# A change to a kernel

A Trainium2 kernel in raw Bass for eight cores. Each change is traced through the code before it is run; then its result is given, and at the end why.

## The inputs

From the reference program:

~~~python
kernel_name = 'mk_seq_preln_d1_jaxref_2048_5c7816'
def setup_inputs(seed: int = 0):
    np.random.seed(seed)
    _w = jnp.asarray
    def _L0_attn_setup():
        import jax, jax.numpy as jnp
        import numpy as np
        B, S, H = (2, 2048, 2048)
        NH, HD = (16, H // 16)
        WINDOW = 1024
        THETA = 10000.0
        EPS = 1e-06
        def rmsnorm(x, w):
            var = jnp.mean(jnp.square(x), axis=-1, keepdims=True)
            return x * jax.lax.rsqrt(var + EPS) * w
        def rope(x, cos, sin):
            d2 = x.shape[-1] // 2
            x1, x2 = (x[..., :d2], x[..., d2:])
            c = cos[None, :, None, :]
            s = sin[None, :, None, :]
            return jnp.concatenate([x1 * c - x2 * s, x2 * c + x1 * s], axis=-1)
        key = jax.random.key(seed)
        k1, k2, k3 = jax.random.split(key, 3)
        sc = 1.0 / np.sqrt(H)
        return {'hidden_states': jax.random.normal(k1, (B, S, H), dtype=jnp.float32), 'Wqkv': jax.random.normal(k2, (H, 3 * H), dtype=jnp.float32) * sc, 'q_norm_w': jnp.ones((H,), dtype=jnp.float32), 'k_norm_w': jnp.ones((H,), dtype=jnp.float32), 'Wo': jax.random.normal(k3, (H, H), dtype=jnp.float32) * sc}
    _L0_attn_in = _L0_attn_setup()
    def _L0_ffn_setup():
        import jax, jax.numpy as jnp
        import numpy as np
        def ternary_quantize(t, threshold, scale):
            return jnp.where(t > threshold, scale, jnp.where(t < -threshold, -scale, 0.0)).astype(t.dtype)
        key = jax.random.key(seed)
        k1, k2, k3 = jax.random.split(key, 3)
        B, S, D = (4, 4096, 2048)
        x = jax.random.normal(k1, (B, S, D), dtype=jnp.float32)
        weight = jax.random.normal(k2, (D, D), dtype=jnp.float32) * 0.02
        rram_variation = jax.random.normal(k3, (D, D), dtype=jnp.float32) * 0.05
        return {'x': x, 'weight': weight, 'rram_variation': rram_variation}
    _L0_ffn_in = _L0_ffn_setup()
    _d = {
        "L0_attn_hidden_states": _L0_attn_in["hidden_states"],
        "L0_attn_Wqkv": _L0_attn_in["Wqkv"],
        "L0_attn_q_norm_w": _L0_attn_in["q_norm_w"],
        "L0_attn_k_norm_w": _L0_attn_in["k_norm_w"],
        "L0_attn_Wo": _L0_attn_in["Wo"],
        "L0_ffn_weight": _L0_ffn_in["weight"],
        "L0_ffn_rram_variation": _L0_ffn_in["rram_variation"],
    }
    _x0 = _d["L0_attn_hidden_states"]
    _d["L0_attn_hidden_states"] = jax.random.normal(jax.random.fold_in(jax.random.key(seed), 1), (1, 8192, 2048), dtype=_x0.dtype)
    del _x0
    return _d
~~~

## The kernel

This version passes the check below. Parts that the changes do not touch are left out, as marked.

~~~python
import numpy as np
import ml_dtypes
import concourse.bass as bass
import concourse.mybir as mybir
from concourse.bass_utils import run_bass_kernel_spmd
F32 = mybir.dt.float32
BF16 = mybir.dt.bfloat16
AF = mybir.ActivationFunctionType
ALU = mybir.AluOpType
bfdt = ml_dtypes.bfloat16
NCORES = 8
S, D = 8192, 2048
NH = 16
NT = 16
NQ = 8
LN_EPS = 1e-5
RMS_EPS = 1e-6
THETA = 10000.0
NEG = -1e30
V0, Q0, K0, V1, V2, V3, END = 0, 16, 48, 112, 128, 144, 160
BLOCKS = ([(8, V0, Q0)] + [(c, Q0 + 8 * c, Q0 + 8 * (c + 1)) for c in range(4)]
          + [(4 + c, K0 + 16 * c, K0 + 16 * (c + 1)) for c in range(4)]
          + [(9, V1, V2), (10, V2, V3), (11, V3, END)])
HEADS = [12, 13, 14, 15, 0, 1, 2, 3, 4, 5, 6, 7, 8, 9, 10, 11]
POS = {h: p for p, h in enumerate(HEADS)}
VLAG = 1
NSTEP = NH * NQ
NFF = 64
NFF_B = 44
NFF_K = 52
LATE_LOAD_AT = {V1 + 18: 28, V1 + 20: 29, V1 + 23: 30, V1 + 25: 31}
LATE_STORE_AT = {V1 + 19: 13, V1 + 24: 14, V1 + 29: 15}
FF_LATE = {3: 52, 4: 53, 5: 54, 6: 55, 8: 56, 9: 57, 10: 58, 11: 59, 13: 60, 14: 61, 15: 62, 16: 63}
FF_AT = {}
ROPEQ_AT = {}
def plan():
    slots = []
    for c in range(4):
        slots += [Q0 + 8 * c + o for o in ((1, 3, 5, 7) if c % 2 == 0 else (2, 4, 6))]
    for p in range(NH):
        ROPEQ_AT[53 + 36 * p // 15] = p
    for g in range(53, 96):
        if g not in ROPEQ_AT:
            slots += [g] * (2 if g in (91, 93, 95) else 1)
    slots += [97, 98, 100, 102, 103, 105, 107, 108]
    assert len(slots) == NFF_K and sum(g < 96 for g in slots) == NFF_B
    for u, g in enumerate(slots):
        FF_AT.setdefault(g, []).append(u)
plan()
def build_nc():
    nc = bass.Bass("TRN2", target_bir_lowering=False)
    x_d = nc.dram_tensor("x_all", [NT * 128, D], F32, kind="ExternalInput").ap()
    wqkv_d = nc.dram_tensor("wqkv", [12, 128, 8192], F32, kind="ExternalInput").ap()
    wo_d = nc.dram_tensor("wo", [4, 128, 8192], F32, kind="ExternalInput").ap()
    wfT_d = nc.dram_tensor("wfT", [4, 128, 8192], F32, kind="ExternalInput").ap()
    rrT_d = nc.dram_tensor("rrT", [4, 128, 8192], F32, kind="ExternalInput").ap()
    qkw_d = nc.dram_tensor("qkw", [128, 2 * NH], F32, kind="ExternalInput").ap()
    cos_d = nc.dram_tensor("cosT", [128, 2048], F32, kind="ExternalInput").ap()
    sin_d = nc.dram_tensor("sinT", [128, 2048], F32, kind="ExternalInput").ap()
    role_d = nc.dram_tensor("role", [1, 1], mybir.dt.int32, kind="ExternalInput").ap()
    mask_d = nc.dram_tensor("mask", [128, 1280], BF16, kind="ExternalInput").ap()
    y_d = nc.dram_tensor("y", [NQ * 128, D], F32, kind="ExternalOutput").ap()
    vhbm = nc.dram_tensor("vhbm", [3, 128, 8192], BF16, kind="Internal").ap()
    qhbm = nc.dram_tensor("qhbm", [NH, 128, 1024], BF16, kind="Internal").ap()
    ffhbm = nc.dram_tensor("ffhbm", [4, 128, 8192], BF16, kind="Internal").ap()
    ident_dram = nc.inline_tensor(np.eye(128, dtype=bfdt), name="ident_c")
    ones_dram = nc.inline_tensor(np.ones((128, 128), dtype=bfdt), name="ones_c")
    bias_np = np.tile(np.array([LN_EPS, RMS_EPS, 128.0 * RMS_EPS], dtype=np.float32)[None, :], (128, 1))
    bias_dram = nc.inline_tensor(bias_np, name="bias_c")
    def sb(name, shape, dtype):
        return nc.alloc_sbuf_tensor(name, shape, dtype).ap()
    RA = sb("RA", [128, 32768], BF16)
    RB = sb("RB", [128, 32768], BF16)
    RC = sb("RC", [128, 16384], BF16)
    RW = sb("RW", [128, 16384], BF16)
    stg = sb("stg", [128, 4096], BF16)
    sq = sb("sq", [128, 1024], F32)
    tmp = sb("tmp", [128, 1024], BF16)
    ident = sb("ident", [128, 128], BF16)
    ones = sb("ones", [128, 128], BF16)
    qkw = sb("qkw_s", [128, 2 * NH], F32)
    bias = sb("bias", [128, 3], F32)
    bnst = sb("bnst", [128, 48], F32)
# ... lines 84 to 90 left out
    thr = sb("thr", [128, 4], F32)
    role = sb("role_s", [1, 1], mybir.dt.int32)
    ps = nc.alloc_psum_tensor("ps", [128, 4096], F32).ap()
    psb = ps.bitcast(BF16)
# ... lines 95 to 97 left out
    RA32, RB32, RC32, RW32 = (r.bitcast(F32) for r in (RA, RB, RC, RW))
    stg32 = stg.bitcast(F32)
    def xslot(t):
        return RB32[:, 2048 * (t % 4):2048 * (t % 4 + 1)]
    def xln(t):
        return RB[:, 16384 + 2048 * (t % 2):16384 + 2048 * (t % 2 + 1)]
    def xlnT(d, tok, n):
        return RA[:, 2048 * d + tok:2048 * d + tok + n]
    def rows(region, width, off, stride, n, m):
        return bass.AP(region.tensor, off, [[width, 128], [stride, n], [1, m]])
    def bank(b):
        return ps[:, 512 * b:512 * (b + 1)]
    def bankb(b, n):
        return psb[:, 1024 * b:1024 * b + n]
    def wslot(b):
        return RW[:, 8192 * (b % 2):8192 * (b % 2 + 1)]
    def kT(h, tok, n):
        return RB[:, 2048 * h + tok:2048 * h + tok + n]
    def qT(p, tok, n):
        return RC[:, 1024 * p + tok:1024 * p + tok + n]
    def vstg(n):
        return stg[:, 512 * (n % 4):512 * (n % 4 + 1)]
    QACC = [3, 4]
    KACC = [6, 7, 3, 4]
    ONESB = [5, 5, 5, 6, 7, 5]
    q_hl = [RB[:, 16384 + 512 * i:16384 + 512 * (i + 1)] for i in range(4)]
    q_root = [RB32[:, 8192 + 512 * i:8192 + 512 * (i + 1)] for i in range(2)]
    q_rawc, q_raws = RB32[:, 9216:10240], RB32[:, 10240:11264]
    q_cos, q_sin = RB[:, 22528:23552], RB[:, 23552:24576]
    k_hl = ([tmp[:, 512 * i:512 * (i + 1)] for i in range(2)] + [sq.bitcast(BF16)[:, 1024 + 512 * i:1536 + 512 * i] for i in range(2)]
            + [stg[:, 2048 + 512 * i:2048 + 512 * (i + 1)] for i in range(4)])
    k_rawc, k_raws = RC32[:, 4096:6144], RC32[:, 6144:8192]
    k_cos, k_sin = RC[:, 4096:6144], RC[:, 6144:8192]
    def sqs(n):
        return sq[:, 512 * (n % 2):512 * (n % 2 + 1)]
    def fw(k):
        if k < NFF_B // 2:
            return RB32[:, 12288 + 1024 * (k % 2):12288 + 1024 * (k % 2 + 1)]
        return RC32[:, 4096 + 1024 * (k % 2):4096 + 1024 * (k % 2 + 1)]
    def fr(k):
        if k < NFF_B // 2:
            return RB32[:, 14336 + 1024 * (k % 2):14336 + 1024 * (k % 2 + 1)]
        return RC32[:, 6144 + 1024 * (k % 2):6144 + 1024 * (k % 2 + 1)]
    def fo(u):
        if u >= NFF_K:
            return stg[:, 2048 + 512 * (u % 4):2048 + 512 * (u % 4 + 1)]
        return stg[:, 512 * (u % 8):512 * (u % 8 + 1)]
    mask_first, mask_last, mask_all = RW[:, 0:128], RW[:, 128:256], RW[:, 256:1280]
    def sm(n):
        c = 4672 + 1152 * (n % 2)
        return RW32[:, c:c + 1152]
    sqb = sq.bitcast(BF16)
    def prob(n):
        if n % 3 == 2:
            return sqb[:, 0:1152]
        return RW[:, 13952 + 1152 * (n % 3):13952 + 1152 * (n % 3 + 1)]
    def pT(n):
        return stg[:, 1152 * (n % 2):1152 * (n % 2 + 1)]
    VBASE = [0, 8192, 24576]
    def vtile(h, t):
        c, o = h // 4, 128 * (h % 4)
        if c == 3:
            return RC[:, 8192 + 512 * t + o:8192 + 512 * t + o + 128]
        return RA[:, VBASE[c] + 512 * t + o:VBASE[c] + 512 * t + o + 128]
    def scores(n):
        return ps[:, 0:1152] if n % 2 == 0 else ps[:, 1408:2560]
    WOB = [24576, 0, 8192, 16384]
    def x2(j, c0, n):
        return RA32[:, 2048 * j + c0:2048 * j + c0 + n]
    def xq(j):
        return stg[:, 2048 * (j % 2):2048 * (j % 2 + 1)]
    def ffw(c, d):
        if c < 2:
            return RW[:, 8192 * c + 512 * d:8192 * c + 512 * (d + 1)]
        return RB[:, 8192 * (c - 2) + 512 * d:8192 * (c - 2) + 512 * (d + 1)]
    def sem(name):
        return nc.alloc_semaphore(name)
    c_in = [sem(f"c_in{i}") for i in range(5)]
    x_in = [sem(f"x_in{i}") for i in range(4)]
    ln_bn, ln_aggr, ln_std, ln_rcp, ln_rs, ln_out = (sem(n) for n in ("ln_bn", "ln_aggr", "ln_std", "ln_rcp", "ln_rs", "ln_out"))
    xt6_pe, xt7_pe, xt6_out, xt7_out = (sem(n) for n in ("xt6_pe", "xt7_pe", "xt6_out", "xt7_out"))
    w_in = [[sem(f"w_in{s}{k}") for k in range(4)] for s in range(2)]
    pj_mm, pj_free = sem("pj_mm"), sem("pj_free")
    v0_spill = [sem(f"v0_spill{i}") for i in range(4)]
    v_spill = [sem(f"v_spill{i}") for i in range(4)]
    rms_acc, hl_out, ones_mm, rms_std, tab = (sem(n) for n in ("rms_acc", "hl_out", "ones_mm", "rms_std", "tab"))
    rms_rcp = sem("rms_rcp")
    qtab_in = [sem("qtab_in0"), sem("qtab_in1")]
    ktab_in = [sem(f"ktab_in{i}") for i in range(4)]
    q_rope, k_rope = sem("q_rope"), sem("k_rope")
    q_spill = [sem("q_spill0"), sem("q_spill1")]
    rope_t, rope_m = sem("rope_t"), sem("rope_m")
    fw_in = [sem(f"fw_in{i}") for i in range(2)]
    fr_in = [sem(f"fr_in{i}") for i in range(2)]
    ff_gt, ff_lt, ff_out = sem("ff_gt"), sem("ff_lt"), sem("ff_out")
    ff_spill = [sem(f"ff_spill{i}") for i in range(2)]
    mask_in = sem("mask_in")
    q_back = [sem(f"q_back{i}") for i in range(2)]
    v_back = [sem(f"v_back{i}") for i in range(3)]
    s_mm, s_max, p_exp, p_rcp, p_out = (sem(n) for n in ("s_mm", "s_max", "p_exp", "p_rcp", "p_out"))
    t5_pe, t6_pe, t5_out, t6_out, pv_mm, o_out = (sem(n) for n in ("t5_pe", "t6_pe", "t5_out", "t6_out", "pv_mm", "o_out"))
    wo_in = [sem(f"wo_in{i}") for i in range(4)]
    xr_in = [sem(f"xr_in{i}") for i in range(8)]
    ff_back = [sem(f"ff_back{i}") for i in range(4)]
    wo_mm, x2_out, l2_bn, l2_aggr, l2_std, l2_thr, l2_gt, xq_out = (
        sem(n) for n in ("wo_mm", "x2_out", "l2_bn", "l2_aggr", "l2_std", "l2_thr", "l2_gt", "xq_out"))
    xq5_pe, xq6_pe, xqT_out, ff_mm, y_res = (sem(n) for n in ("xq5_pe", "xq6_pe", "xqT_out", "ff_mm", "y_res"))
    y_out = [sem("y_out0"), sem("y_out1")]
    with nc.Block() as block:
        @block.sync
        def _(e):
            e.dma_start(out=bias[:], in_=bias_dram.ap()).then_inc(c_in[0], 16)
            e.dma_start(out=xslot(0), in_=x_d[0:128, :]).then_inc(x_in[0], 16)
            e.dma_start(out=ident[:], in_=ident_dram.ap()).then_inc(c_in[1], 16)
            e.dma_start(out=xslot(1), in_=x_d[128:256, :]).then_inc(x_in[1], 16)
            e.dma_start(out=ones[:], in_=ones_dram.ap()).then_inc(c_in[2], 16)
            e.dma_start(out=qkw[:], in_=qkw_d).then_inc(c_in[3], 16)
            e.dma_start(out=role[:], in_=role_d).then_inc(c_in[4], 16)
            e.wait_ge(w_in[0][2], 16)
            for t in range(2, NT):
                if t >= 4:
                    e.wait_ge(ln_out, t - 3)
                e.dma_start(out=xslot(t), in_=x_d[128 * t:128 * (t + 1), :]).then_inc(x_in[t % 4], 16)
            def ff_load(k):
                c, i = divmod(k, 8)
                if k >= 2:
                    e.wait_ge(ff_out, 2 * k - 2)
                e.dma_start(out=fw(k), in_=wfT_d[c][:, 1024 * i:1024 * (i + 1)]).then_inc(fw_in[k % 2], 16)
                e.dma_start(out=fr(k), in_=rrT_d[c][:, 1024 * i:1024 * (i + 1)]).then_inc(fr_in[k % 2], 16)
            def ff_store(q, half):
                e.wait_ge(ff_out, 4 * q + 4)
                e.dma_start(out=ffhbm[q // 4][:, 2048 * (q % 4):2048 * (q % 4 + 1)],
                            in_=stg[:, 2048 * half:2048 * (half + 1)]).then_inc(ff_spill[q % 2], 16)
            ff_load(0)
            ff_load(1)
            e.wait_ge(xt7_pe, NT)
            e.dma_start(out=q_rawc, in_=cos_d[:, 1024:2048]).then_inc(qtab_in[0], 16)
            e.dma_start(out=q_raws, in_=sin_d[:, 1024:2048]).then_inc(qtab_in[1], 16)
            for g in range(Q0, V1):
                for u in FF_AT.get(g, []):
                    if u % 2 and u // 2 + 2 < NFF_K // 2:
                        if u // 2 + 2 == NFF_B // 2:
                            e.wait_ge(q_spill[1], 16 * 8)
                        ff_load(u // 2 + 2)
                    if u % 4 == 3:
                        ff_store(u // 4, u // 4 % 2)
                if g in ROPEQ_AT:
                    p = ROPEQ_AT[g]
                    if p >= 4:
                        e.wait_ge(q_rope, p + 1)
                        e.dma_start(out=qhbm[p], in_=qT(p, 0, 1024)).then_inc(q_spill[p // 8], 16)
            e.wait_ge(ff_out, NFF_K)
            for g in range(V1, V3):
                c, t = 1 + (g - V1) // 16, g % 16
                e.wait_ge(pj_free, g + 1)
                e.dma_start(out=vhbm[c][:, 512 * t:512 * (t + 1)], in_=vstg(g)).then_inc(v_spill[g % 4], 16)
                if g < V1 + 4:
                    s = slice(512 * t, 512 * (t + 1))
                    e.dma_start(out=k_rawc[:, s], in_=cos_d[:, s]).then_inc(ktab_in[t], 16)
                    e.dma_start(out=k_raws[:, s], in_=sin_d[:, s]).then_inc(ktab_in[t], 16)
                if g == V1 + 15:
                    e.wait_ge(tab, 12)
                    ff_load(NFF_K // 2)
                    ff_load(NFF_K // 2 + 1)
                if g in LATE_LOAD_AT:
                    ff_load(LATE_LOAD_AT[g])
                if g in LATE_STORE_AT:
                    ff_store(LATE_STORE_AT[g], 1)
            e.wait_ge(pj_mm, V3)
            e.dma_start(out=RW[:, 0:1280], in_=mask_d).then_inc(mask_in, 16)
            e.wait_ge(k_rope, 32)
            e.dma_start(out=rows(RC, 16384, 4096, 1024, 4, 1024),
                        in_=bass.AP(qhbm.tensor, 4 * 131072, [[1024, 128], [131072, 4], [1, 1024]])).then_inc(q_back[0], 16)
            e.wait_ge(pj_mm, END)
            for i in range(4):
                e.wait_ge(v0_spill[i], 16 * 4)
                e.wait_ge(v_spill[i], 16 * 8)
            for c, n in ((0, 4), (1, 18)):
                e.wait_ge(pv_mm, n)
                e.dma_start(out=RA[:, VBASE[c]:VBASE[c] + 8192], in_=vhbm[c]).then_inc(v_back[c], 16)
            e.wait_ge(pv_mm, 32)
            e.dma_start(out=rows(RC, 16384, 8192, 1024, 8, 1024),
                        in_=bass.AP(qhbm.tensor, 8 * 131072, [[1024, 128], [131072, 8], [1, 1024]])).then_inc(q_back[1], 16)
            e.wait_ge(pv_mm, 48)
            e.dma_start(out=RA[:, VBASE[2]:VBASE[2] + 8192], in_=vhbm[2]).then_inc(v_back[2], 16)
            for j in (4, 5):
                e.dma_start(out=x2(j, 0, 2048), in_=x_d[1024 + 128 * j:1152 + 128 * j, :]).then_inc(xr_in[j], 16)
            for c, j0 in ((0, 0), (1, 2), (2, 6)):
                e.wait_ge(pv_mm, 64 + 32 * c)
                for j in (j0, j0 + 1):
                    e.dma_start(out=x2(j, 0, 2048), in_=x_d[1024 + 128 * j:1152 + 128 * j, :]).then_inc(xr_in[j], 16)
            for i in range(2):
                e.wait_ge(ff_spill[i], 16 * 8)
            e.dma_start(out=RW[:, 0:8192], in_=ffhbm[0]).then_inc(ff_back[0], 16)
            e.dma_start(out=RW[:, 8192:16384], in_=ffhbm[1]).then_inc(ff_back[1], 16)
            e.wait_ge(wo_mm, 32)
            e.dma_start(out=RB[:, 0:8192], in_=ffhbm[2]).then_inc(ff_back[2], 16)
            e.dma_start(out=RB[:, 8192:16384], in_=ffhbm[3]).then_inc(ff_back[3], 16)
            for n in range(32):
                c, j = divmod(n, NQ)
                e.wait_ge(y_res, n + 1)
                e.dma_start(out=y_d[128 * j:128 * (j + 1), 512 * c:512 * (c + 1)],
                            in_=sq[:, 512 * (n % 2):512 * (n % 2 + 1)]).then_inc(y_out[n % 2], 16)
            e.wait_ge(y_out[0], 16 * 16)
            e.wait_ge(y_out[1], 16 * 16)
        @block.gpsimd
        def _(e):
            def w_load(b):
                c, g0, g1 = BLOCKS[b]
                if b >= 2:
                    e.wait_ge(pj_mm, BLOCKS[b - 2][2] + (6 if b == 9 else 0))
                for k in range(4):
                    e.dma_start(out=wslot(b)[:, 2048 * k:2048 * (k + 1)],
                                in_=wqkv_d[c][:, 2048 * k:2048 * (k + 1)]).then_inc(w_in[b % 2][k], 16)
            w_load(0)
            for t in range(NT):
                if t == 10:
                    e.wait_ge(ln_out, 13)
                    w_load(1)
                e.wait_ge(pj_free, t + 1)
                e.dma_start(out=vhbm[0][:, 512 * t:512 * (t + 1)], in_=vstg(t)).then_inc(v0_spill[t % 4], 16)
            for b in range(2, 12):
                w_load(b)
            def wo_load(c, k):
                e.dma_start(out=RB[:, WOB[c] + 2048 * k:WOB[c] + 2048 * (k + 1)],
                            in_=wo_d[c][:, 2048 * k:2048 * (k + 1)]).then_inc(wo_in[c], 16)
            for n in range(NSTEP):
                e.wait_ge(p_rcp, n + 1)
                e.tensor_scalar(out=prob(n), in0=prob(n), scalar1=rinv[:, n % 2:n % 2 + 1], scalar2=1.0, op0=ALU.mult,
                                op1=ALU.mult).then_inc(p_out, 1)
                if n >= 36 and n % 32 in (4, 8, 12, 16):
                    c = n // 32 - 1
                    e.wait_ge(s_mm, 32 * (c + 1))
                    wo_load(c, n % 32 // 4 - 1)
                if n in (106, 114, 122):
                    k = (n - 106) // 8
                    e.wait_ge(s_mm, 8 * (13 + k))
                    wo_load(3, k)
            e.wait_ge(s_mm, NSTEP)
            wo_load(3, 3)
        @block.tensor
        def _(e):
            e.wait_ge(c_in[1], 16)
            def w_wait(b, k):
                e.wait_ge(w_in[b % 2][k], 16 * (b // 2 + 1))
            def bank_free(g):
                if g >= 3:
                    e.wait_ge(pj_free, g - 2)
            def v_group(b, g, t):
                bank_free(g)
                for d in range(16):
                    if t == 0 and d % 4 == 0:
                        w_wait(b, d // 4)
                    m = e.matmul(bank(g % 3), xlnT(d, 128 * t, 128), wslot(b)[:, 512 * d:512 * (d + 1)],
                                 start=(d == 0), stop=(d == 15))
                m.then_inc(pj_mm, 1)
            def qk_group(b, g, hh, tok, first):
                bank_free(g)
                for d in range(16):
                    if first and d % 4 == 0:
                        w_wait(b, d // 4)
                    m = e.matmul(bank(g % 3), wslot(b)[:, 512 * d + 128 * hh:512 * d + 128 * (hh + 1)],
                                 xlnT(d, tok, 512), start=(d == 0), stop=(d == 15))
                m.then_inc(pj_mm, 1)
            def sum_rows(n, hl):
                if n == 0:
                    e.wait_ge(c_in[2], 16)
                e.wait_ge(hl_out, 2 * (n + 1))
                if n in (1, 2):
                    e.wait_ge(rms_std, n)
                if n == 5:
                    e.wait_ge(rms_std, 3)
                e.matmul(bank(ONESB[n]), ones[:], hl[0], start=True, stop=False)
                e.matmul(bank(ONESB[n]), ones[:], hl[1], start=False, stop=True).then_inc(ones_mm, 1)
            e.wait_ge(c_in[4], 16)
            has_halo = e.value_load(role[0:1, 0:1])
            for t in range(NT + VLAG):
                if t < NT:
                    e.wait_ge(ln_out, t + 1)
                    for d in range(16):
                        if d == 0 and t >= 1:
                            e.wait_ge(xt6_out, t)
                        if d == 8 and t >= 1:
                            e.wait_ge(xt7_out, t)
                        m = e.transpose(psb[:, 6144 + 128 * d:6144 + 128 * (d + 1)], xln(t)[:, 128 * d:128 * (d + 1)], ident[:])
                        if d == 7:
                            m.then_inc(xt6_pe, 1)
                    m.then_inc(xt7_pe, 1)
                if t >= VLAG:
                    e.wait_ge(xt6_out, t - VLAG + 1)
                    e.wait_ge(xt7_out, t - VLAG + 1)
                    v_group(0, t - VLAG, t - VLAG)
            for c in range(4):
                for hh in range(4):
                    for g in range(2):
                        qk_group(1 + c, Q0 + 8 * c + 2 * hh + g, hh, 1024 + 512 * g, hh == 0 and g == 0)
            for c in range(4):
                for hh in range(4):
                    for g in range(4):
                        n = K0 + 16 * c + 4 * hh + g
                        qk_group(5 + c, n, hh, 512 * g, hh == 0 and g == 0)
                        if n == 49:
                            sum_rows(0, q_hl[0:2])
                        if n == 51:
                            sum_rows(1, q_hl[2:4])
            for c in range(3):
                for t in range(NT):
                    n = V1 + 16 * c + t
                    v_group(9 + c, n, t)
                    if n in (115, 117, 119, 121):
                        g = (n - 115) // 2
                        sum_rows(2 + g, k_hl[2 * g:2 * g + 2])
            def q_ap(n):
                p, j = divmod(n, NQ)
                return qT(p, 128 * j, 128)
            def s_part(n, base, k0, k1, halo):
                p, j = divmod(n, NQ)
                cut = min(max(NQ - j, k0), k1) if not halo else k0
                masked = [(0, mask_first)] if k0 == 0 and cut == 0 else []
# ... lines 417 to 427 left out
            def s_wide(n, halo):
                p, j = divmod(n, NQ)
                if j == 0:
                    e.wait_ge(k_rope, 2 * (p + 1))
                if n == 32:
                    e.wait_ge(q_back[0], 16)
                if n == 64:
                    e.wait_ge(q_back[1], 16)
                base, l0 = (0, 0) if n % 2 == 0 else (1408, 1)
                s_part(n, base, l0, l0 + 4, halo)
                s_part(n, base, l0 + 4, l0 + 8, halo)
            def s_last(n, halo):
                if n % 2 == 0:
                    s_part(n, 0, 8, 9, halo).then_inc(s_mm, 1)
                else:
                    s_part(n, 1408, 0, 1, halo).then_inc(s_mm, 1)
            e.wait_ge(mask_in, 16)
            e.wait_ge(pj_free, END)
            def wo_part(n, p0, p1):
                j, c = divmod(n, 4)
                for p in range(p0, p1):
                    h = HEADS[p]
                    m = e.matmul(bank(n % 4), qT(p, 128 * j, 128), RB[:, WOB[c] + 512 * h:WOB[c] + 512 * (h + 1)],
                                 start=(p == 0), stop=(p == NH - 1))
                if p1 == NH:
                    m.then_inc(wo_mm, 1)
# ... lines 454 to 501 left out
            def xq_T(j):
                e.wait_ge(xq_out, j + 1)
                if j >= 1:
                    e.wait_ge(xqT_out, 2 * j)
                for d in range(16):
                    m = e.transpose(psb[:, 5120 + 128 * d:5120 + 128 * (d + 1)], xq(j)[:, 128 * d:128 * (d + 1)], ident[:])
                    if d == 7:
                        m.then_inc(xq5_pe, 1)
                m.then_inc(xq6_pe, 1)
            for j in range(NQ):
# ... lines 512 to 515 left out
                for c in range(4):
# ... lines 517 to 519 left out
                    if n >= 4:
                        e.wait_ge(x2_out, n - 3)
                    wo_part(n, NH - 1 if n < 3 else 0, NH)
                    if j >= 1 and c == 2:
                        xq_T(j - 1)
            for c in range(4):
                for j in range(NQ):
# ... lines 527 to 531 left out
                    if n < 4:
                        e.wait_ge(x2_out, 29 + n)
                    else:
                        e.wait_ge(y_res, n - 3)
                    for d in range(16):
# ... lines 537 to 541 left out
        def _(e):
            e.wait_ge(c_in[0], 16)
            def v_evac(g):
                e.wait_ge(pj_mm, g + 1)
                if g < Q0 and g >= 4:
                    e.wait_ge(v0_spill[g % 4], 16 * (g // 4))
                if g == V1:
                    e.wait_ge(ff_spill[0], 16 * 7)
                if V1 + 4 <= g < V3:
                    e.wait_ge(v_spill[g % 4], 16 * ((g - V1) // 4))
                dst = vstg(g) if g < V3 else RC[:, 8192 + 512 * (g - V3):8192 + 512 * (g - V3 + 1)]
                e.copy(dst, bank(g % 3)).then_inc(pj_free, 1)
            for t in range(NT + VLAG + 1):
                if t < NT:
                    e.wait_ge(ln_aggr, t + 1)
                    e.activation(out=std[:, t % 2:t % 2 + 1], in_=mv[:, 2 * (t % 2) + 1:2 * (t % 2) + 2], func=AF.Sqrt,
                                 bias=LN_EPS).then_inc(ln_std, 1)
                if 1 <= t <= NT:
                    e.wait_ge(xt7_pe, t)
                    e.copy(rows(RA, 32768, 2048 * 8 + 128 * (t - 1), 2048, 8, 128),
                           bankb(7, 1024)).then_inc(xt7_out, 1)
                if t < NT:
                    e.wait_ge(ln_rs, t + 1)
                    if t >= 2:
                        e.wait_ge(xt7_pe, t - 1)
                    e.activation(out=xln(t), in_=xslot(t), func=AF.Identity, scale=rs[:, t % 2:t % 2 + 1],
                                 bias=nmr[:, t % 2:t % 2 + 1]).then_inc(ln_out, 1)
                if t >= VLAG + 1:
                    v_evac(t - VLAG - 1)
            def rms_root(n, dst, scale, b):
                e.wait_ge(ones_mm, n + 1)
                e.activation(out=dst, in_=bank(ONESB[n]), func=AF.Sqrt, scale=scale, bias=b).then_inc(rms_std, 1)
            e.wait_ge(c_in[3], 16)
            for g in range(Q0, V1):
                k = g - Q0
                if g < K0:
                    h, tg = k // 2, k % 2
                    dst, wcol = qT(POS[h], 512 * tg, 512), qkw[:, h:h + 1]
                else:
                    h, tg = (g - K0) // 4, (g - K0) % 4
                    dst, wcol = kT(h, 512 * tg, 512), qkw[:, NH + h:NH + h + 1]
                e.wait_ge(pj_mm, g + 1)
                if g == K0 + 32:
                    e.wait_ge(ones_mm, 2)
                if g == K0 + 36:
                    e.wait_ge(tab, 4)
                if g == K0 + 44:
                    e.wait_ge(q_rope, NH)
                if g == K0 + 48:
                    e.wait_ge(ff_out, NFF_B)
                e.activation(out=dst, in_=bank(g % 3), func=AF.Identity, scale=wcol)
                if k >= 2:
# ... lines 594 to 597 left out
                if g == 52:
                    rms_root(1, q_root[1], 1.0 / 16.0, 128.0 * RMS_EPS)
            for g in range(V1, END):
                if g == V3:
                    e.wait_ge(ff_out, NFF)
                v_evac(g)
                if g in (116, 118, 120, 122):
                    n = (g - 116) // 2
                    if n == 0:
                        e.wait_ge(rms_acc, 96)
                    if n >= 2:
                        e.wait_ge(tab, 4 + 2 * (n - 1))
                    rms_root(2 + n, sqs(n), 1.0 / 2048.0, RMS_EPS)
            for i in range(NSTEP + 4):
                n = i - 3
                if 0 <= n < NSTEP:
                    e.wait_ge(t6_pe, n + 1)
                    if n >= 2:
                        e.wait_ge(pv_mm, n - 1)
                    e.copy(pT(n)[:, 640:1152], bankb(6, 512)).then_inc(t6_out, 1)
                if i < NSTEP:
                    e.wait_ge(s_max, i + 1)
                    if i >= 3:
                        e.wait_ge(t6_pe, i - 2)
                    if i >= 4:
                        e.wait_ge(p_rcp, i - 3)
                    e.activation(out=prob(i), in_=sm(i), func=AF.Exp, scale=-1.0, bias=negm[:, i % 4:i % 4 + 1],
                                 accum_out=rowsum[:, i % 4:i % 4 + 1]).then_inc(p_exp, 1)
                if i >= 7 and i % 4 == 3:
                    qd = (i - 7) // 4
                    p = qd // 2
# ... lines 629 to 639 left out
        def _(e):
            for t in range(NT + 1):
                if t < NT:
                    e.wait_ge(x_in[t % 4], 16 * (t // 4 + 1))
                    b0 = 24 * (t % 2)
# ... lines 645 to 651 left out
                if t >= 1:
                    e.wait_ge(xt6_pe, t)
                    e.tensor_copy(out=rows(RA, 32768, 128 * (t - 1), 2048, 8, 128), in_=bankb(6, 1024)).then_inc(xt6_out, 1)
                if t < NT:
                    r, m = rs[:, t % 2:t % 2 + 1], mv[:, 2 * (t % 2):2 * (t % 2) + 1]
                    e.wait_ge(ln_std, t + 1)
                    if t >= 2:
                        e.wait_ge(ln_out, t - 1)
                    e.reciprocal(r, std[:, t % 2:t % 2 + 1]).then_inc(ln_rcp, 1)
                    e.wait_ge(ln_rcp, t + 1)
                    e.scalar_tensor_tensor(nmr[:, t % 2:t % 2 + 1], m, -1.0, r, ALU.mult, ALU.mult).then_inc(ln_rs, 1)
            def ff_unit(u):
                k, c = u // 2, slice(512 * (u % 2), 512 * (u % 2 + 1))
                e.wait_ge(fw_in[k % 2], 16 * (k // 2 + 1))
                if u >= 1:
                    e.wait_ge(ff_out, u)
                t = tmp if u < NFF_K else sq.bitcast(BF16)
                e.tensor_single_scalar(t[:, 0:512], fw(k)[:, c], 0.2, ALU.is_gt).then_inc(ff_gt, 1)
                e.wait_ge(ff_gt, u + 1)
                e.scalar_tensor_tensor(t[:, 512:1024], fw(k)[:, c], -0.2, t[:, 0:512], ALU.is_lt, ALU.subtract).then_inc(ff_lt, 1)
                e.wait_ge(fr_in[k % 2], 16 * (k // 2 + 1))
                e.wait_ge(ff_lt, u + 1)
                if u == 0:
                    for i in range(4):
                        e.wait_ge(v0_spill[i], 16 * 4)
                if u % 4 == 0 and u > NFF_K:
                    e.wait_ge(ff_spill[(u // 4 - 1) % 2], 16 * ((u // 4 - 1) // 2 + 1))
                elif u % 4 == 0 and u >= 8:
                    e.wait_ge(ff_spill[u // 4 % 2], 16 * (u // 8))
                e.scalar_tensor_tensor(fo(u), fr(k)[:, c], 1.0 / 0.6, t[:, 512:1024], ALU.mult, ALU.subtract).then_inc(ff_out, 1)
            def split(n, acc, hl):
                e.tensor_copy(out=hl[0], in_=bank(acc)).then_inc(hl_out, 1)
                e.wait_ge(hl_out, 2 * n + 1)
                e.tensor_sub(hl[1], bank(acc), hl[0]).then_inc(hl_out, 1)
            def tables(n, r, rawc, raws, cosr, sinr):
                e.wait_ge(rms_std, n + 1)
                e.reciprocal(r, r).then_inc(rms_rcp, 1)
                e.wait_ge(rms_rcp, n + 1)
                e.tensor_mul(cosr, rawc, r).then_inc(tab, 1)
                e.tensor_mul(sinr, raws, r).then_inc(tab, 1)
            def rope(k, z, cosr, sinr, done):
                e.tensor_mul(tmp[64:128, :], z[0:64, :], sinr[0:64, :]).then_inc(rope_t, 1)
                e.tensor_mul(tmp[0:64, :], z[64:128, :], sinr[64:128, :]).then_inc(rope_t, 1)
                e.wait_ge(rope_t, 2 * k + 2)
                e.tensor_mul(z, z, cosr).then_inc(rope_m, 1)
                e.wait_ge(rope_m, k + 1)
                e.tensor_add(z, z, tmp[:]).then_inc(done, 1)
            nrope = nff = 0
            for g in range(Q0, V1):
                k = g - Q0
                acc = bank(QACC[k % 2]) if g < K0 else bank(KACC[(g - K0) % 4])
                if g == K0:
                    e.wait_ge(rms_acc, 32)
# ... lines 705 to 708 left out
                if k < 2 or 0 <= g - K0 < 4:
                    e.tensor_copy(out=acc, in_=sqs(k)).then_inc(rms_acc, 1)
                else:
                    e.wait_ge(rms_acc, k - 1)
                    e.tensor_add(acc, acc, sqs(k)).then_inc(rms_acc, 1)
                if g in (50, 52):
                    n = (g - 50) // 2
                    e.wait_ge(qtab_in[0], 16)
                    e.wait_ge(qtab_in[1], 16)
                    c = slice(512 * n, 512 * (n + 1))
                    tables(n, q_root[n], q_rawc[:, c], q_raws[:, c], q_cos[:, c], q_sin[:, c])
                if g in ROPEQ_AT:
                    p = ROPEQ_AT[g]
                    if p == 0:
                        e.wait_ge(tab, 4)
                    else:
                        e.wait_ge(q_rope, p)
                    e.wait_ge(ff_out, nff)
                    rope(p, qT(p, 0, 1024), q_cos, q_sin, q_rope)
                    nrope = p + 1
                for u in FF_AT.get(g, []):
                    if nrope:
                        e.wait_ge(q_rope, nrope)
                    nff = u + 1
                    ff_unit(u)
            def k_table(n):
                c = slice(512 * n, 512 * (n + 1))
                e.wait_ge(ktab_in[n], 32)
                tables(2 + n, sqs(n), k_rawc[:, c], k_raws[:, c], k_cos[:, c], k_sin[:, c])
            e.wait_ge(rms_acc, 96)
            e.wait_ge(ff_out, NFF_K)
            split(2, KACC[0], k_hl[0:2])
            split(3, KACC[1], k_hl[2:4])
            e.wait_ge(ff_spill[1], 16 * 6)
            split(4, KACC[2], k_hl[4:6])
            split(5, KACC[3], k_hl[6:8])
            e.wait_ge(q_spill[0], 16 * 4)
            for n in range(4):
                k_table(n)
            e.wait_ge(tab, 12)
            for k in range(32):
                p, half = divmod(k, 2)
                z = kT(HEADS[p], 1024 * half, 1024)
                c = slice(1024 * half, 1024 * (half + 1))
                if k >= 1:
                    e.wait_ge(k_rope, k)
                else:
                    e.wait_ge(q_rope, NH)
                rope(16 + k, z, k_cos[:, c], k_sin[:, c], k_rope)
                if k in FF_LATE:
                    ff_unit(FF_LATE[k])
            for i in range(NSTEP + 3):
                if i < NSTEP:
# ... lines 762 to 805 left out
            for n in range(32):
                c, j = divmod(n, NQ)
                e.wait_ge(ff_mm, n + 1)
                if n >= 2:
                    e.wait_ge(y_out[n % 2], 16 * (n // 2))
                e.scalar_tensor_tensor(sq[:, 512 * (n % 2):512 * (n % 2 + 1)], bank(n % 4), -0.3, x2(j, 512 * c, 512),
                                       ALU.mult, ALU.add).then_inc(y_res, 1)
    return nc
_NC_CACHE = {}
def kernel(L0_attn_hidden_states, L0_attn_Wqkv, L0_attn_q_norm_w, L0_attn_k_norm_w,
           L0_attn_Wo, L0_ffn_weight, L0_ffn_rram_variation):
    X = np.ascontiguousarray(np.asarray(L0_attn_hidden_states, dtype=np.float32)
                             .reshape(S, D))
    def blocks(w):
        n = w.shape[1] // 512
        return np.ascontiguousarray(w.reshape(16, 128, n, 512).transpose(2, 1, 0, 3).reshape(n, 128, 8192))
# ... lines 822 to 826 left out
    kw = np.asarray(L0_attn_k_norm_w, dtype=np.float32)
    qkw = np.ascontiguousarray(np.concatenate([qw.reshape(NH, 128).T, kw.reshape(NH, 128).T], axis=1))
    inv_freq = 1.0 / THETA ** (np.arange(0, 64, dtype=np.float64) / 64.0)
    if "nc" not in _NC_CACHE:
# ... lines 831 to 843 left out
        fr = inv_freq[:, None] * pos[None, :]
# ... lines 845 to 862 left out
~~~

## The check

Each version is built for the chip and then run in the instruction-level simulator with its race detector on. The run must end, and the outputs must be finite and agree with the reference within bounds. A version can fail by a data race, a semaphore race, a deadlock, NaN or inf, wrong values, a read of memory that it has not written, or a refusal by the build. The simulator fills memory that was never written with NaN and refuses most reads of bytes that still belong to an earlier tile.

## Change 1, to the kernel above

~~~diff
--- before.py
+++ after.py
@@ -26,22 +26,20 @@
 VLAG = 1
 NSTEP = NH * NQ
 NFF = 64
-NFF_B = 44
-NFF_K = 52
-LATE_LOAD_AT = {V1 + 18: 28, V1 + 20: 29, V1 + 23: 30, V1 + 25: 31}
-LATE_STORE_AT = {V1 + 19: 13, V1 + 24: 14, V1 + 29: 15}
-FF_LATE = {3: 52, 4: 53, 5: 54, 6: 55, 8: 56, 9: 57, 10: 58, 11: 59, 13: 60, 14: 61, 15: 62, 16: 63}
+NFF_B = 48
+NFF_K = 56
+FF_LATE = {3: 56, 4: 57, 5: 58, 6: 59, 8: 60, 9: 61, 10: 62, 11: 63}
 FF_AT = {}
 ROPEQ_AT = {}
 def plan():
-    slots = []
-    for c in range(4):
-        slots += [Q0 + 8 * c + o for o in ((1, 3, 5, 7) if c % 2 == 0 else (2, 4, 6))]
+    slots = [Q0 + 5, Q0 + 7]
+    for c in range(1, 4):
+        slots += [Q0 + 8 * c + o for o in (1, 3, 5, 7)]
     for p in range(NH):
         ROPEQ_AT[53 + 36 * p // 15] = p
     for g in range(53, 96):
         if g not in ROPEQ_AT:
-            slots += [g] * (2 if g in (91, 93, 95) else 1)
+            slots += [g] * (2 if g in (64, 76, 83, 90, 92, 94, 95) else 1)
     slots += [97, 98, 100, 102, 103, 105, 107, 108]
     assert len(slots) == NFF_K and sum(g < 96 for g in slots) == NFF_B
     for u, g in enumerate(slots):
@@ -191,6 +189,7 @@
     fr_in = [sem(f"fr_in{i}") for i in range(2)]
     ff_gt, ff_lt, ff_out = sem("ff_gt"), sem("ff_lt"), sem("ff_out")
     ff_spill = [sem(f"ff_spill{i}") for i in range(2)]
+    fwl_in, frl_in, ffl_spill = ([sem(f"{n}{i}") for i in range(2)] for n in ("fwl_in", "frl_in", "ffl_spill"))
     mask_in = sem("mask_in")
     q_back = [sem(f"q_back{i}") for i in range(2)]
     v_back = [sem(f"v_back{i}") for i in range(3)]
@@ -207,14 +206,15 @@
         @block.sync
         def _(e):
             e.dma_start(out=bias[:], in_=bias_dram.ap()).then_inc(c_in[0], 16)
+            e.dma_start(out=role[:], in_=role_d).then_inc(c_in[4], 16)
             e.dma_start(out=xslot(0), in_=x_d[0:128, :]).then_inc(x_in[0], 16)
             e.dma_start(out=ident[:], in_=ident_dram.ap()).then_inc(c_in[1], 16)
             e.dma_start(out=xslot(1), in_=x_d[128:256, :]).then_inc(x_in[1], 16)
             e.dma_start(out=ones[:], in_=ones_dram.ap()).then_inc(c_in[2], 16)
-            e.dma_start(out=qkw[:], in_=qkw_d).then_inc(c_in[3], 16)
-            e.dma_start(out=role[:], in_=role_d).then_inc(c_in[4], 16)
             e.wait_ge(w_in[0][2], 16)
             for t in range(2, NT):
+                if t == 4:
+                    e.dma_start(out=qkw[:], in_=qkw_d).then_inc(c_in[3], 16)
                 if t >= 4:
                     e.wait_ge(ln_out, t - 3)
                 e.dma_start(out=xslot(t), in_=x_d[128 * t:128 * (t + 1), :]).then_inc(x_in[t % 4], 16)
@@ -224,23 +224,24 @@
                     e.wait_ge(ff_out, 2 * k - 2)
                 e.dma_start(out=fw(k), in_=wfT_d[c][:, 1024 * i:1024 * (i + 1)]).then_inc(fw_in[k % 2], 16)
                 e.dma_start(out=fr(k), in_=rrT_d[c][:, 1024 * i:1024 * (i + 1)]).then_inc(fr_in[k % 2], 16)
-            def ff_store(q, half):
-                e.wait_ge(ff_out, 4 * q + 4)
-                e.dma_start(out=ffhbm[q // 4][:, 2048 * (q % 4):2048 * (q % 4 + 1)],
-                            in_=stg[:, 2048 * half:2048 * (half + 1)]).then_inc(ff_spill[q % 2], 16)
+            e.wait_ge(pj_mm, Q0 + 2)
             ff_load(0)
+            e.wait_ge(pj_mm, Q0 + 4)
             ff_load(1)
-            e.wait_ge(xt7_pe, NT)
-            e.dma_start(out=q_rawc, in_=cos_d[:, 1024:2048]).then_inc(qtab_in[0], 16)
-            e.dma_start(out=q_raws, in_=sin_d[:, 1024:2048]).then_inc(qtab_in[1], 16)
             for g in range(Q0, V1):
+                if g == Q0 + 20:
+                    e.dma_start(out=q_rawc, in_=cos_d[:, 1024:2048]).then_inc(qtab_in[0], 16)
+                    e.dma_start(out=q_raws, in_=sin_d[:, 1024:2048]).then_inc(qtab_in[1], 16)
                 for u in FF_AT.get(g, []):
                     if u % 2 and u // 2 + 2 < NFF_K // 2:
                         if u // 2 + 2 == NFF_B // 2:
                             e.wait_ge(q_spill[1], 16 * 8)
                         ff_load(u // 2 + 2)
                     if u % 4 == 3:
-                        ff_store(u // 4, u // 4 % 2)
+                        q = u // 4
+                        e.wait_ge(ff_out, u + 1)
+                        e.dma_start(out=ffhbm[q // 4][:, 2048 * (q % 4):2048 * (q % 4 + 1)],
+                                    in_=stg[:, 2048 * (q % 2):2048 * (q % 2 + 1)]).then_inc(ff_spill[q % 2], 16)
                 if g in ROPEQ_AT:
                     p = ROPEQ_AT[g]
                     if p >= 4:
@@ -255,14 +256,6 @@
                     s = slice(512 * t, 512 * (t + 1))
                     e.dma_start(out=k_rawc[:, s], in_=cos_d[:, s]).then_inc(ktab_in[t], 16)
                     e.dma_start(out=k_raws[:, s], in_=sin_d[:, s]).then_inc(ktab_in[t], 16)
-                if g == V1 + 15:
-                    e.wait_ge(tab, 12)
-                    ff_load(NFF_K // 2)
-                    ff_load(NFF_K // 2 + 1)
-                if g in LATE_LOAD_AT:
-                    ff_load(LATE_LOAD_AT[g])
-                if g in LATE_STORE_AT:
-                    ff_store(LATE_STORE_AT[g], 1)
             e.wait_ge(pj_mm, V3)
             e.dma_start(out=RW[:, 0:1280], in_=mask_d).then_inc(mask_in, 16)
             e.wait_ge(k_rope, 32)
@@ -287,7 +280,8 @@
                 for j in (j0, j0 + 1):
                     e.dma_start(out=x2(j, 0, 2048), in_=x_d[1024 + 128 * j:1152 + 128 * j, :]).then_inc(xr_in[j], 16)
             for i in range(2):
-                e.wait_ge(ff_spill[i], 16 * 8)
+                e.wait_ge(ff_spill[i], 16 * 7)
+                e.wait_ge(ffl_spill[i], 16)
             e.dma_start(out=RW[:, 0:8192], in_=ffhbm[0]).then_inc(ff_back[0], 16)
             e.dma_start(out=RW[:, 8192:16384], in_=ffhbm[1]).then_inc(ff_back[1], 16)
             e.wait_ge(wo_mm, 32)
@@ -316,8 +310,25 @@
                     w_load(1)
                 e.wait_ge(pj_free, t + 1)
                 e.dma_start(out=vhbm[0][:, 512 * t:512 * (t + 1)], in_=vstg(t)).then_inc(v0_spill[t % 4], 16)
-            for b in range(2, 12):
+            def ffl_load(k):
+                c, i = divmod(k, 8)
+                e.dma_start(out=fw(k), in_=wfT_d[c][:, 1024 * i:1024 * (i + 1)]).then_inc(fwl_in[k % 2], 16)
+                e.dma_start(out=fr(k), in_=rrT_d[c][:, 1024 * i:1024 * (i + 1)]).then_inc(frl_in[k % 2], 16)
+            def ffl_store(q):
+                e.wait_ge(ff_out, 4 * q + 4)
+                e.dma_start(out=ffhbm[q // 4][:, 2048 * (q % 4):2048 * (q % 4 + 1)],
+                            in_=stg[:, 2048:4096]).then_inc(ffl_spill[q % 2], 16)
+            for b in range(2, 11):
                 w_load(b)
+            e.wait_ge(tab, 12)
+            ffl_load(28)
+            ffl_load(29)
+            w_load(11)
+            e.wait_ge(ff_out, 58)
+            ffl_load(30)
+            ffl_store(14)
+            ffl_load(31)
+            ffl_store(15)
             def wo_load(c, k):
                 e.dma_start(out=RB[:, WOB[c] + 2048 * k:WOB[c] + 2048 * (k + 1)],
                             in_=wo_d[c][:, 2048 * k:2048 * (k + 1)]).then_inc(wo_in[c], 16)
@@ -662,20 +673,29 @@
                     e.scalar_tensor_tensor(nmr[:, t % 2:t % 2 + 1], m, -1.0, r, ALU.mult, ALU.mult).then_inc(ln_rs, 1)
             def ff_unit(u):
                 k, c = u // 2, slice(512 * (u % 2), 512 * (u % 2 + 1))
-                e.wait_ge(fw_in[k % 2], 16 * (k // 2 + 1))
+                late = u >= NFF_K
+                t = sq.bitcast(BF16) if late else tmp
+                if late:
+                    e.wait_ge(fwl_in[k % 2], 16 * ((u - NFF_K) // 4 + 1))
+                else:
+                    e.wait_ge(fw_in[k % 2], 16 * (k // 2 + 1))
                 if u >= 1:
                     e.wait_ge(ff_out, u)
-                t = tmp if u < NFF_K else sq.bitcast(BF16)
                 e.tensor_single_scalar(t[:, 0:512], fw(k)[:, c], 0.2, ALU.is_gt).then_inc(ff_gt, 1)
                 e.wait_ge(ff_gt, u + 1)
                 e.scalar_tensor_tensor(t[:, 512:1024], fw(k)[:, c], -0.2, t[:, 0:512], ALU.is_lt, ALU.subtract).then_inc(ff_lt, 1)
-                e.wait_ge(fr_in[k % 2], 16 * (k // 2 + 1))
+                if late:
+                    e.wait_ge(frl_in[k % 2], 16 * ((u - NFF_K) // 4 + 1))
+                else:
+                    e.wait_ge(fr_in[k % 2], 16 * (k // 2 + 1))
                 e.wait_ge(ff_lt, u + 1)
                 if u == 0:
                     for i in range(4):
                         e.wait_ge(v0_spill[i], 16 * 4)
-                if u % 4 == 0 and u > NFF_K:
-                    e.wait_ge(ff_spill[(u // 4 - 1) % 2], 16 * ((u // 4 - 1) // 2 + 1))
+                if u == NFF_K:
+                    e.wait_ge(ff_spill[1], 16 * 7)
+                elif u == NFF_K + 4:
+                    e.wait_ge(ffl_spill[0], 16)
                 elif u % 4 == 0 and u >= 8:
                     e.wait_ge(ff_spill[u // 4 % 2], 16 * (u // 8))
                 e.scalar_tensor_tensor(fo(u), fr(k)[:, c], 1.0 / 0.6, t[:, 512:1024], ALU.mult, ALU.subtract).then_inc(ff_out, 1)
@@ -739,7 +759,7 @@
             e.wait_ge(ff_out, NFF_K)
             split(2, KACC[0], k_hl[0:2])
             split(3, KACC[1], k_hl[2:4])
-            e.wait_ge(ff_spill[1], 16 * 6)
+            e.wait_ge(ff_spill[1], 16 * 7)
             split(4, KACC[2], k_hl[4:6])
             split(5, KACC[3], k_hl[6:8])
             e.wait_ge(q_spill[0], 16 * 4)
~~~

### Trace

1. The diff, in order:
   - Constants and `plan()`: `NFF_B` 48, `NFF_K` 56, a new slot list, and `FF_LATE` for units 56..63.
   - New semaphores `fwl_in`, `frl_in`, `ffl_spill`, two each.
   - Sync start: the `role` load moves earlier and `qkw` moves to t == 4.
   - Sync: `ff_load(0)` and `ff_load(1)` now follow `pj_mm` waits. The `xt7_pe` wait goes, and the q tables load at g = 36. The store is inlined.
   - Sync: the late loads and stores leave. The final wait becomes `ff_spill` 16*7 plus `ffl_spill`.
   - GpSimd: `ffl_load` and `ffl_store` go around `w_load(11)`.
   - Vector: `ff_unit` gets late branches, and `split(4)` waits for 16*7.

2. Do the assertions in `plan()` hold? The ROPEQ keys are 53, 55, 57, 60, 62, 65, 67, 69, 72, 74, 77, 79, 81, 84, 86, 89. None of 64, 76, 83, 90, 92, 94, 95 is among them. Q slots: 2 + 3*4 = 14. From 53 to 95 there are 43 - 16 = 27 values, plus 7 doubles, giving 34. So 48 slots lie below 96, and with the last 8 there are 56. Both assertions hold.

3. Early loads. Unit 0 is at g = 21, unit 1 at 23, unit 2 at 25. `ff_load(0)` waits `pj_mm` 18 and `ff_load(1)` waits 20. Could Vector block groups 16..19? Its units start at g = 21, so nothing before that needs fw. Group 16 needs `w_load(1)`, which waits only `ln_out` 13, fed by x loads that sync issued earlier. ACT's `c_in[3]` wait is met by the load at t == 4, ahead of all the `pj_mm` waits. PE's `c_in[4]` load is second on sync. No cycle.

4. The removed `e.wait_ge(xt7_pe, NT)` protected q_rawc (RB32 9216..10240), which overlaps xln (RB32 8192..10240). The new issue point is behind `e.wait_ge(pj_mm, Q0 + 4)`. Group 19 is after every xln transpose in PE's program, and the Trainium skill's TensorE page says matmuls start and complete in program order. The xln reads are therefore finished. At g = 36 sync has passed unit 7 (g = 35), whose store waits `ff_out` 8. Vector first needs the tables at g = 50. It closes.

5. Region switch. `fw(k)` uses RB32 for k < 24, hence units 0..47, all at g <= 95. ACT writes kT(12) at RB 24576 from g = 96, behind `ff_out` NFF_B = 48. `ff_load(23)` is issued at u = 43 (g = 93) and waits `ff_out` 44. `ff_load(24)` goes at u = 45 (g = 94), waiting `q_spill[1]` 128 for qT(8..15), all roped by g = 89, and `ff_out` 46. `ff_load(27)` goes at u = 51. Units 52..55 need loads 26 and 27, which are present. Closed.

6. Early stores: q = 0..13, seven per parity. u = 8 waits `ff_spill[0]` 16; u = 52 waits `ff_spill[1]` 96, which covers q = 1..11. ACT at V1 waits `ff_spill[0]` 112, which covers q = 12, the last store on half 0. `split(4)` writes stg 2048.. and now waits `ff_spill[1]` 112, which covers q = 13. The raised count matches the added store.

7. The k tables go into RC32 4096..8192, the same bytes as fw and fr for k >= 24. Sync's `e.wait_ge(ff_out, NFF_K)` is now 56, so units 48..55 have read. Vector's wait of 56 before `split(2)` also frees tmp.

8. Late loads. GpSimd runs `w_load(10)` (pj_mm 112), then waits `tab` 12. Can tab reach 12 without `w_load(11)`? It needs `sum_rows(2..5)` after groups 115..121, all in block 9, and ACT's roots after groups 116..122. Block 9 was loaded earlier; sync's v spills depend only on `pj_free`. Yes. `tab` 12 is 4 for q plus 8 for k, so every k_rawc and k_raws read is over and loads 28 and 29 are free to write. Plain F32 copies are legal on the GpSimd queue.

9. Semaphore values. u = 56, 57: k = 28, `fwl_in[0]` 16. u = 58, 59: k = 29, `fwl_in[1]` 16. u = 60, 61: (4)//4 + 1 = 2, `fwl_in[0]` 32. u = 62, 63: `fwl_in[1]` 32. Load 30 is issued after `ff_out` 58, which follows the complete load 28 being consumed, so two increments are not in flight on one semaphore. Load 31 follows the `ff_out` 60 wait inside `ffl_store(14)`, so fw(29) has been read.

10. Late deadlock? Units 56..59 need loads 28 and 29 only. Store 14 then fires. u = 60 waits `ffl_spill[0]` 16 before rewriting stg 2048. Units 62 and 63 need load 31, issued right after store 14. Store 15 needs `ff_out` 64. `w_load(11)` needs `pj_mm` 128, supplied by block 9. ACT's `ff_out` 64 at V3 comes after all vstg evacuations, so sync is not held. No cycle. Unit 56 waits `ff_spill[1]` 112; k_hl[4:8] was consumed before tab 12.

11. The final consumer: sync waits `ff_spill` 112 on both plus `ffl_spill` 16 on both, which covers q = 0..15 before any `ff_back`. RW is used there only after `pv_mm` 128, as before.

12. Store 15 reads stg 2048..4096, while `pT(1)` covers stg 1152..2304 and ACT writes 1792..2304 of it. What orders them? Printed ACT lines wait only `t6_pe`. In the old kernel store 15 sat on sync, and the only printed wait for it is also the late one, so no printed completion wait ordered it there either. The attention lines of PE and Vector are partly left out, so an ordering or a leftover `ff_spill` wait of 128 cannot be judged. Store 15 is issued after unit 63 at rope step 11, with twenty rope steps still before attention, so the two are far apart in time. This stays an open residual risk, not a demonstrated fault.

13. Scratch: late units use sq words 0..512, and `late` agrees with `fo`'s `u >= NFF_K` at 56. sqs(0) was last read by the k tables on Vector before `tab` 12. ACT waits `ff_out` 64 before exp can write `prob` into sq. Closed.

14. Weighing: every count, region switch and new queue order that is printed closes. The riskiest new access is the GpSimd load into RC over the k tables, closed by `e.wait_ge(tab, 12)`. The residual risk is store 15 against `pT(1)`, or an unseen old count. The forecast is a pass, with moderate confidence.

Verdict before the run: it passes the check (chance of passing: 63 in 100).

### Result

The version failed with a data race.

~~~text
RaceCondition: Single-core race (core 0)
WRITE(stg) without proper synchronization with prior op READ(stg) that updates ffl_spill1 to 16, but this WRITE only waited on ffl_spill1 >= 0. The prior op is SDMA packets on SWDGE queue 0 (qPoolDynamic) engines 0,1,2,3,4,5,6,7,8,9,10,11,12,13,14,15 (#73 on engine 0).
Prior Instruction I-505 :  PL DMACopy out=[dt.bfloat16@ffhbm_set+3151872:[[8192, 128], [1, 2048]]] in=[dt.bfloat16@stg_set+2048:[[4096, 128], [1, 2048]]] queue=qPoolDynamic mode=Copy oob_is_err=True cce_op=AluOpType.bypass single_packet=False ant_dge_precooked=False  update:S[ffl_spill1]+=16
Current Instruction I-13383 : ACT TensorCopy out=[dt.bfloat16@stg_set+1792:[[4096, 128], [1, 512]]] in=[dt.bfloat16@ps_set+6144:[[8192, 128], [1, 512]]]  update:S[t6_out]++1
~~~

## Why change 1 failed

Another version passed the same check. Against the failing version:

~~~diff
--- before.py
+++ after.py
@@ -619,6 +619,7 @@
                     if n >= 2:
                         e.wait_ge(tab, 4 + 2 * (n - 1))
                     rms_root(2 + n, sqs(n), 1.0 / 2048.0, RMS_EPS)
+            e.wait_ge(ffl_spill[1], 16)
             for i in range(NSTEP + 4):
                 n = i - 3
                 if 0 <= n < NSTEP:
~~~

The message names the pair. I-505 is `ffl_store(15)`, reading `stg[:, 2048:4096]` on qPoolDynamic. I-13383 is ACT's `e.copy(pT(n)[:, 640:1152], bankb(6, 512))` for n = 1, writing stg 1792 to 2304. They share columns 2048 to 2303. Nothing printed waits for `ffl_spill[1]` before that copy: sync's wait comes later, and ACT's `e.wait_ge(ff_out, NFF)` shows only that Vector produced the data.

The passing kernel put store 15 on sync, ahead of the `mask_d` load. PE's `e.wait_ge(mask_in, 16)` precedes every attention transpose, and so `t6_pe`. Both DMAs span 128 partitions, k = 16. The Trainium skill's DMA page says a later descriptor in one engine's queue completes only after earlier ones finished reading. This is likely how the checker accepted it. Moving the store to GpSimd removed that cover.

The repair, `e.wait_ge(ffl_spill[1], 16)` on ACT before the attention loop, cures the race: store 15 is that semaphore's only increment. It adds no cycle, since the store needs `ff_out` 64, already awaited at V3.

The rule, from the DMA page, is that on a DMA's own semaphore only the full increment, not a partial count, shows it finished. A chip has the same hazard: a late read by the store could put pT values into ffhbm, though twenty rope steps make it improbable (not run).

The trace in hindsight. Step 12 found the right bytes and the right pair, then left them as an open risk instead of naming the fault. It said "no printed completion wait ordered it there either". By the DMA page's statement above, the printed `e.wait_ge(mask_in, 16)` on PE did order the store's read: sync issued the mask load after `ff_store(15, 1)` on the same queue, with the same 16 engines. Comparing which DMA followed the store on each queue would have shown the loss. After the move, the next DMA on GpSimd is a `wo_load` at n = 36, far behind `pT(1)`.

The step also leaned on distance in time, which orders nothing, and treated the missing wait as a matter for unseen lines. The writer is ACT's copy, whose only wait at n = 1, on `t6_pe`, is printed, and no line left out can wait on `ffl_spill`, since the diff creates that name. Step 14 then ranked this as residual and forecast a pass. Step 6 rightly matched the early stores with the waits that free both halves of `stg`; the last late store got no such match. The recounted slots, loads and semaphore values in the other steps hold.

To carry over. When a DMA store moves to another queue, find which later DMA on the old queue, with the same engines, had its completion awaited before the source buffer was reused, and if that cover is gone and no awaited later DMA on the new queue gives it, require another ordering, such as an explicit wait on the store's own semaphore.
